# A change to a kernel

A Trainium2 kernel in raw Bass. Each change is traced through the code before it is run; then its result is given, and at the end why.

## The inputs

The reference program's inputs, by name, type and shape:

~~~text
x: float32 [12500, 256]
src: int32 [200000]
dst: int32 [200000]
edge_weight: float32 [200000]
L0_gnn_W: float32 [2, 4, 256, 32]
L0_gnn_b: float32 [2, 4, 32]
L0_gnn_att: float32 [1, 4, 64]
L0_gnn_scale: float32 [2, 4, 32]
L0_gnn_offset: float32 [2, 4, 32]
L1_gnn_W_msg: float32 [512, 256]
L1_gnn_b_msg: float32 [256]
L1_gnn_W_upd: float32 [512, 256]
L1_gnn_b_upd: float32 [256]
L1_gnn_gamma: float32 [256]
L1_gnn_beta: float32 [256]
~~~

## The kernel

This version passes the check below. Parts that the changes do not touch are left out, as marked.

~~~python
import concourse.bass as bass
from concourse import mybir
from contextlib import ExitStack
f32 = mybir.dt.float32
i32 = mybir.dt.int32
bf16 = mybir.dt.bfloat16
f16 = mybir.dt.float16
ALU = mybir.AluOpType
ACT = mybir.ActivationFunctionType
AX = mybir.AxisListType
N = 12500
E = 200000
NT = 98
NP = 49
LASTR = N - 97 * 128
NROW = NT * 128
# ... lines 17 to 20 left out
PERT = 17
LASTC = 12
NCH = 97 * PERT + LASTC
NG = -(-NCH // 4)
NC = 13
NH = 7
BL = 3
NB = 108
# ... lines 29 to 36 left out
PIECE = 5
NQ = 4
# ... lines 39 to 49 left out
C_ID, C_IO, C_LT, C_PID, C_TIL, C_DUMP, C_LIM = 0, 128, 256, 384, 385, 398, 400
# ... lines 51 to 71 left out
U_EDGE = {"u0": 13, "u1": 12}
U_ROOT = 2 + 16
U_NORM = 7 + U_ROOT
U_X1 = 11 + U_ROOT + U_NORM
U_MID = U_X1 + 2
U_FIN = 5 + 2 * U_NORM
TABS = [(kind, c0, min(c0 + 4, NC)) for kind in range(2) for c0 in range(0, NC, 4)]
# ... lines 79 to 87 stand in the diff
SHARED.update({"g_" + n: ("b_" + m, 2 * NP) for n, m in (("n1", "nm"), ("b1", "bn"), ("a1", "ag"))})
SHARED.update({f"f_g{g + 4}": (f"e_g{g}", 16 * ((NGA - g + 3) // 4)) for g in range(4)})
SHARED.update({"e_" + n: ("s_" + m, NB) for n, m in (("d", "val"), ("u", "u"), ("oh", "q"), ("it", "c"), ("mk", "oc"), ("ix", "od"), ("ti", "df"))})
# ... lines 91 to 97 stand in the diff
            e.wait_ge(sem, v)
    else:
        e.wait_ge(sem, v)
def drive(e, total, u, body, head=1, tail=0):
# ... lines 102 to 112 left out
            yield j, g - 8 * j
def tile_of(n):
    return min(n // PERT, NT - 1)
LAST_ROW = [min(2 * PERT * (p + 1), NCH) - 1 for p in range(NP)]
# ... lines 117 to 124 stand in the diff
    for p in range(NP):
        start, per = hurry.get(p, (steps, 1))
        for o in range(steps):
            g = first[p] + (o if o < start else start + (o - start) // per)
            at.setdefault(g, []).append((p, o))
# ... lines 130 to 136 stand in the diff
    return max(0, tile_of(min(4 * j + 3, NCH - 1)) // 2 + 1 - QL)
def dense(g, at):
    return at.get(g, ())
def sorting(body):
# ... lines 141 to 146 left out
def halves(g):
    return min(2 * g, -(-NCH // 2))
def gate(e, s):
    e.sem_inc(s, 1)
def known(j, *conditions):
    return isinstance(j, int) and any(f(j) for f in conditions)
def gnn(nc, x, xT, src, dst, ew, srcB, dstB, ewB, dst0, W0, b0, att, scale, offset, Wm, bm, Wu, bu, gam, bet, cst, out):
    ctx = ExitStack()
    with ctx:
# ... lines 156 to 158 left out
        def S(name):
            name = SHARED[name][0] if name in SHARED else name
            if name not in sems:
                sems[name] = ctx.enter_context(nc.semaphore("q_" + name))
            return sems[name]
        def base(name):
            return SHARED[name][1] if name in SHARED else 0
        def waitn(e, name, v):
            if not isinstance(v, int) or v > 0:
                e.wait_ge(S(name), v + base(name))
# ... lines 169 to 183 left out
        d_p = dram("d_p", (NROW, 256))
# ... lines 185 to 188 left out
        big = sb("big", [128, NT + 1, 256])
# ... lines 190 to 195 left out
        ident = c[:, C_ID:C_ID + 128]
# ... lines 197 to 207 left out
        wm = sb("wm", [128, 2, 512])
        wut = sb("wut", [128, 2, 256])
        bbt = sb("bbt", [128, 256])
        def carve(buf, start=0):
            at = [start]
            def take(*shape):
                n = 1
                for s in shape:
                    n *= s
                v = buf[:, at[0]:at[0] + n]
                at[0] += n
                assert at[0] <= buf.shape[1], at[0]
                if len(shape) == 1:
                    return v
                names = "abcd"[:len(shape)]
                return v.rearrange(f"p ({' '.join(names)}) -> p {' '.join(names)}",
                                   **{k: s for k, s in zip(names, shape)})
            return take
        PS = [ctx.enter_context(nc.psum_tensor(f"ps{i}", [128, 512], f32)) for i in range(8)]
# ... lines 227 to 232 left out
        def q4(ap):
            return ap.rearrange("p (a b) -> p a b", a=4)
        def q2(ap):
            return ap.rearrange("p (a b) -> p a b", a=2)
# ... lines 237 to 244 left out
        take = carve(scr[:, :])
# ... lines 246 to 248 left out
        flat = big[:, :, :].rearrange("p a b -> p (a b)")
        take = carve(flat)
# ... lines 251 to 270 left out
        take = carve(flat, 9856)
# ... lines 272 to 276 left out
        take = carve(flat)
# ... lines 278 to 281 left out
        take = carve(flat, 256)
# ... lines 283 to 286 left out
        take = carve(tabs[:, :])
# ... lines 288 to 290 left out
        take = carve(scr[:, :])
# ... lines 292 to 304 left out
        take = carve(A)
        padi = take(128).bitcast(i32)
        before = take(100)
        diag = take(100)
        thr, first, rows, part, lower, flag, wide, wlr = (take(1) for _ in range(8))
# ... lines 310 to 330 left out
        take = carve(A)
# ... lines 332 to 343 left out
        def FS(j):
            return q2(PS[1 + j % 2][:, 0:256])
        def SD(j):
            return PS[1 + j % 2][:, 256:264]
# ... lines 348 to 358 stand in the diff
        take = carve(scr[:, 0:4096])
        SW.append(take(PIECE, 256))
        OHW = [take(PIECE, 128) for _ in range(3)]
        IT = [take(128) for _ in range(3)]
        TI = take(NT, NQ).bitcast(i32)
        XR = scr[:, 4096:4608].rearrange("p (a b) -> p a b", a=2)
# ... lines 365 to 372 stand in the diff
        GM, BB = attb[:, :], scb[:, :]
        take = carve(big[:, :, :].rearrange("p a b -> p (a b)"))
        uS = take(1600).bitcast(i32)
        uD = take(1600).bitcast(i32)
# ... lines 377 to 388 left out
        def sm(g, a, n):
            return small[:, g % 4, a:a + n]
# ... lines 391 to 399 left out
        def done(j, last, lag=0):
            return isinstance(j, int) and not 0 <= j - lag < last
        def AC(p):
            return q2(PS[4 + p % 2][:, :])
# ... lines 404 to 427 left out
        def _(e):
# ... lines 429 to 471 left out
            e.dma_start(wm[:, :, 0:256], Wm[0:256, :].rearrange("(k p) n -> p k n", p=128)).then_inc(s_w, 16)
            e.dma_start(wm[:, :, 256:512], Wm[256:512, :].rearrange("(k p) n -> p k n", p=128)).then_inc(s_w, 16)
# ... lines 474 to 514 left out
            for g in range(E_END):
# ... lines 516 to 528 left out
                for p, o in dense(g, AT_B):
# ... lines 530 to 536 left out
                    if o == 17:
                        waitn(e, "b_pq", pq(p, 0) + 1)
                        e.dma_start(pair(d_p, p), PB).then_inc(S("b_s3"), 16)
# ... lines 540 to 549 left out
            def spread(n):
                waitn(e, "f_ot", BL * (n - 1))
                r0, r1 = 4 * BL * n, min(4 * BL * (n + 1), NS)
                e.dma_start(LBC[n % 2][:, 0:(r1 - r0) * 128], d_loc[r0:r1, :].rearrange("(o a) b -> o (a b)", o=1).to_broadcast([128, (r1 - r0) * 128]))\
                 .then_inc(S(f"f_l{n % 2}"), 16)
            spread(0)
            for g in range(F_END):
                if g % BL == 0 and BL * (g // BL + 1) < NG:
# ... lines 558 to 572 stand in the diff
                        else:
                            e.dma_start(out[p * 256:p * 256 + 128, :], UH[p % 3][:, 0, :]).then_inc(S(f"g_st{p % 3}"), 16)
                            e.dma_start(out[p * 256 + 128:N, :], UH[p % 3][0:LASTR, 1, :]).then_inc(S(f"g_st{p % 3}"), 16)
            finished(e)
        @block.gpsimd
        def _(e):
# ... lines 579 to 587 left out
            e.indirect_dma_start(out=row_i[0:NT + 1, :], out_offset=None, in_=dst.rearrange("(p c) -> p c", p=125),
# ... lines 589 to 592 left out
            def sort(j):
                q = j - 8
                if 0 <= q < NB:
# ... lines 596 to 598 left out
                    e.indirect_dma_start(out=FWN[q % 2], out_offset=None, in_=d_ts[0:256 * (k + 1), :],
# ... lines 600 to 612 left out
                if 0 <= q < NB:
# ... lines 614 to 622 left out
                    e.tensor_scalar(EQ[q % 2][L], EQ[q % 2][L], 0.0, None, ALU.is_equal).then_inc(S("s_eq"), 1)
# ... lines 624 to 626 left out
                if 0 <= j - 7 < 2 * NC:
                    k, cc = (j - 7) // NC, (j - 7) % NC
                    t, d = ((dstF, gD.bitcast(i32)), (srcF, gS.bitcast(i32)))[k]
                    e.indirect_dma_start(out=d[:, cc, :], out_offset=None, in_=t,
# ... lines 631 to 634 left out
            def gath0(g):
# ... lines 636 to 638 left out
                e.indirect_dma_start(out=GB[g % 4].rearrange("p a b -> p (a b)"), out_offset=None, in_=runs_m,
# ... lines 640 to 642 left out
            stored_own(e)
            stored_p(e)
            waitn(e, "e_d", NGA)
# ... lines 646 to 654 stand in the diff
                finished(e)
                for u, v in ((uS, src), (uD, dst), (uW, ew)):
                    e.dma_start(u[0:LS, :], v.rearrange("(p c) -> p c", p=LS)).then_inc(S("u_l"), 16)
                e.dma_start(wm[:, :, 0:256], Wm[0:256, :].rearrange("(k p) n -> p k n", p=128)).then_inc(S("u_l"), 16)
                e.dma_start(wm[:, :, 256:512], Wm[256:512, :].rearrange("(k p) n -> p k n", p=128)).then_inc(S("u_l"), 16)
# ... lines 660 to 665 left out
                def edges(name, tables, acc):
                    def one(j, g, i):
                        waitn(e, name + "v", j * U_EDGE[name] + U_KEYS[name])
                        go(e)
                        for t, k, o in tables:
                            e.indirect_dma_start(out=o[0:LS, :], out_offset=None, in_=t,
# ... lines 672 to 674 left out
                        e.indirect_dma_start(out=acc, out_offset=bass.IndirectOffsetOnAxis(ap=uix[0:LS, :], axis=0),
# ... lines 676 to 679 left out
                def middle(j, g, i):
# ... lines 681 to 690 left out
                    e.dma_start(d_p[bass.ds(j * 128, 128), :], vPQ[:, 0:256]).then_inc(S("u_s"), 16)
# ... lines 692 to 694 left out
                edges("u1", ((d_p, uk2, uG), (d_q, uki, uQ)), acc1)
# ... lines 696 to 713 left out
        def _(e):
# ... lines 715 to 718 left out
            e.activation(tfp[L], doubled(tileA[L]), ACT.Copy).then_inc(S("s_pc"), 1)
            e.wait_ge(S("s_inw"), 32)
            e.activation(payp[L, :, 3], doubled(wB[L]), ACT.Copy).then_inc(S("s_pc"), 1)
            e.activation(payp[L, :, 1], doubled(tileA[L]), ACT.Copy, scale=128.0).then_inc(S("s_pc"), 1)
            def parts(j):
                if j == 1:
                    e.wait_ge(S("s_wr"), 1)
                    e.activation(payp[L, :, 4], doubled(wB[L]), ACT.Copy).then_inc(S("s_pc"), 1)
                if j == 2:
                    e.wait_ge(S("s_prep"), P_NODE)
                    e.activation(payp[L, :, 2], doubled(srB[L]), ACT.Relu, bias=1.0).then_inc(S("s_pc"), 1)
                if j == 3:
                    e.wait_ge(S("s_prep"), P_DST)
                    e.activation(payp[L, :, 0], doubled(dsB[L].bitcast(f32)), ACT.Copy).then_inc(S("s_pc"), 1)
                    e.wait_ge(S("s_wr"), 2)
                    e.activation(payp[L, :, 5], doubled(wB[L]), ACT.Copy).then_inc(S("s_pc"), 1)
                if j in (38, 42):
# ... lines 736 to 739 left out
                    e.activation(grid(locT[:, 0:n * 128], 128), gD[:, h * NH:h * NH + n, :], ACT.Copy).then_inc(S("lt"), 1)
            def block(n):
# ... lines 742 to 744 left out
                if kind == 0:
                    e.activation(tabN[:, c0 * 32:c1 * 32, :], v, ACT.Copy, scale=-1.0).then_inc(s_At, 1)
                else:
                    e.activation(tabS[:, c0 * 32:c1 * 32, :], v, ACT.Copy).then_inc(s_At, 1)
            def evict(q, k):
# ... lines 750 to 752 left out
                e.activation(MSG[q % 2][:, c0:c1, 0:FW], grid(PS[6 + (NE * q + k) % 2][:, 0:(c1 - c0) * FW], FW), ACT.Copy).then_inc(S("s_ev"), 1)
            def upright(q, k):
                waitn(e, "s_tr", 4 * q + k + 1)
                waitn(e, "s_ex", NE * (q - 1))
                n = min(4, PC - 4 * k)
                e.activation(SELT[q % 2][:, 4 * k:4 * k + n, :], q4(PS[4 + k % 2][:, :])[:, 0:n, :], ACT.Copy).then_inc(S("s_sel"), 1)
            def sort(j):
                x, r, l, b = j - 9, j - 8, j - 1, j - 2
                q = j - 3 - LAG
                if 0 <= q < NP:
                    waitn(e, "a_gm", q + 1)
                    waitn(e, f"a_sp{q % 3}", 16 * (q // 3))
                    e.activation(SPL[q % 3][:, :, 0:FW], TS[q % 4], ACT.Copy).then_inc(S("a_hi"), 1)
                q = j - 4 - LAG
                if 0 <= q < NP:
                    waitn(e, "a_r", q + 1)
                    e.activation(SPL[q % 3][:, :, FW:2 * FW], RS, ACT.Copy).then_inc(S("a_m"), 1)
# ... lines 770 to 773 left out
                if 0 <= b < NB:
# ... lines 775 to 777 left out
                    e.activation(TOTS[b % 2][0:NT, :], PS[b % 2][0:NT, 128:256], ACT.Copy).then_inc(S("s_ts"), 1)
# ... lines 779 to 782 left out
                if 0 <= l < NB:
                    waitn(e, "s_L", l + 1)
                    waitn(e, "s_L2", l - 1)
                    e.activation(LB[l % 2], PS[l % 2][:, 0:NT], ACT.Copy).then_inc(S("s_lb"), 1)
                if 0 <= x < NB:
                    evict(x, 2)
                if 0 <= b < NB:
                    waitn(e, "s_L2", b + 1)
                    waitn(e, "s_pr", b - 1)
                    e.activation(LB2[b % 2][L], PS[b % 2][L, 256:256 + NT], ACT.Copy).then_inc(S("s_l2"), 1)
# ... lines 793 to 795 left out
                if 0 <= k < NP:
# ... lines 797 to 799 left out
                    e.activation(TS[k % 4][:, :, 0:128], q2(PS[3][:, 256:512]), ACT.Relu).then_inc(S("a_re"), 1)
# ... lines 801 to 807 left out
                if 0 <= q < NB:
# ... lines 809 to 811 left out
                    e.activation(DD[q % 2], v[:, 0, :].unsqueeze(2).to_broadcast([128, COLS, 2]), ACT.Copy).then_inc(S("s_pt"), 1)
                    waitn(e, "s_id", 3 * (q - 3))
                    e.activation(PT[q % 4], v[:, 1:NPART, :], ACT.Copy).then_inc(S("s_pt"), 1)
# ... lines 815 to 822 left out
            def weigh(g):
                waitn(e, f"e_g{g % 4}", 16 * (g // 4 + 1))
                waitn(e, "e_d", g - 2)
                for s in range(PIECE):
                    v = GB[g % 4][:, s, :]
                    a = e.activation(SW[g % 3][:, s, 0:128], v[:, 0:128], ACT.Copy, scale=v[:, FW + 1:FW + 2])
# ... lines 829 to 838 left out
            def own(j, o):
                if o == 1:
                    waitn(e, "d_mm", j + 1)
                    e.activation(FS(j), FS(j), ACT.Relu).then_inc(S("d_re"), 1)
# ... lines 843 to 846 left out
                if o == 7:
                    waitn(e, "d_var", j + 1)
                    e.activation(SD(j), sm(j % 2, 56, 8), ACT.Sqrt).then_inc(S("d_sq"), 1)
            def node(p, o):
# ... lines 851 to 867 left out
                if o == 14:
# ... lines 869 to 871 left out
                    e.activation(XT1, q4(PS[3][:, :]), ACT.Copy).then_inc(S("b_xt"), 1)
                if o == 16:
                    waitn(e, "b_s3", 16 * p)
                    waitn(e, "b_mm", pq(p, 0) + 1)
# ... lines 876 to 882 stand in the diff
                for j, o in owned(g):
                    own(j, o)
                for p, o in dense(g, AT_B):
                    node(p, o)
# ... lines 887 to 941 stand in the diff
        def _(e):
            e.wait_ge(s_pad, 4)
            e.wait_ge(s_A, A_M)
# ... lines 945 to 949 left out
            def block(n):
# ... lines 951 to 953 left out
                for cc in range(c0, c1):
                    v = (gD, gS)[kind][:, cc, :]
                    m = e.transpose(PS[7][:, (cc - c0) * 128:(cc - c0 + 1) * 128], v, ident)
# ... lines 957 to 965 left out
            def expand(q, k):
                c0, c1 = EVS[k]
                waitn(e, "s_ev", NE * q + k - 1)
                for cc in range(c0, c1):
                    for i in range(3):
                        m = e.matmul(PS[6 + (NE * q + k) % 2][:, (cc - c0) * FW:(cc - c0 + 1) * FW], SELT[q % 2][:, cc, :],
                                     FWN[q % 2][:, i * FW:(i + 1) * FW], start=(i == 0), stop=(i == 2))
                m.then_inc(S("s_ex"), 1)
            def turned(q, k):
                waitn(e, "s_sel", 4 * q + k - 1)
                for cc in range(min(4, PC - 4 * k)):
                    m = e.matmul(PS[4 + k % 2][:, cc * 128:(cc + 1) * 128], OHD[q % 2][:, 4 * k + cc, :], idb, start=True, stop=True)
                m.then_inc(S("s_tr"), 1)
            def sort(j):
                x, r, l, b, f, q = j - 9, j - 8, j - 1, j - 2, j - 4, j - 6
                if 0 <= x < NB:
                    waitn(e, f"s_fw{x % 2}", 16 * (x // 2 + 1))
                    waitn(e, "s_sel", 4 * (x + 1))
                    expand(x, 0)
# ... lines 985 to 991 left out
                if 0 <= x < NB:
                    expand(x, 1)
# ... lines 994 to 1001 left out
                if 0 <= x < NB:
                    expand(x, 2)
# ... lines 1004 to 1021 left out
                if 0 <= x < NB:
                    expand(x, 3)
# ... lines 1024 to 1052 left out
            e.matmul(PS[0][0:NB, 128:128 + NT], NPC[0:NT, :], ident[0:NT, 0:NT], start=True, stop=True).then_inc(S("ip"), 1)
# ... lines 1054 to 1082 left out
            def node(p, o):
                if o == 13:
                    waitn(e, "b_pq", pq(p, 0))
                    waitn(e, "b_xt", p)
                    waitn(e, "b_nm", 2 * (p + 1))
                    for b in range(2):
                        for k in range(2):
                            m = e.transpose(PS[3][:, (2 * b + k) * 128:(2 * b + k + 1) * 128], XN[:, b, k * 128:(k + 1) * 128], ident)
                    m.then_inc(S("b_tr"), 1)
                if o == 15 or (o == 17 and p < QL):
                    n = (o - 15) // 2
                    waitn(e, "b_xt", p + 1)
                    waitn(e, "b_pq", pq(p, n))
                    for b in range(2):
                        v = PS[3][:, b * 256:b * 256 + 256]
                        for k in range(2):
                            m = e.matmul(v, XT1[:, 2 * b + k, :], wm[:, k, n * 256:n * 256 + 256], start=(k == 0), stop=(n == k == 1))
# ... lines 1100 to 1102 left out
            def edge0(g):
# ... lines 1104 to 1113 left out
                for s in range(PIECE):
                    first, end = (i == s == 0), (i == NQ - 1 and s == PIECE - 1)
                    m = e.matmul(AC(p)[:, h, :], OHW[g % 3][:, s, :], SW[g % 3][:, s, :], start=first, stop=end)
                m.then_inc(S("e_d"), 1)
            for g in range(E_END):
                if g < NGA:
                    edge0(g)
                for j, o in owned(g):
                    own(j, o)
                for p, o in dense(g, AT_B):
# ... lines 1124 to 1163 stand in the diff
                    waitn(e, f"g_in{p % 2}", 16 * (p // 2 + 1))
                    for b in range(2):
                        v = PG[:, b * 256:(b + 1) * 256]
                        for k in range(2):
                            e.matmul(v, XTL[p % 2][:, 2 * b + k, :], wut[:, k, :], start=(k == 0), stop=False)
# ... lines 1169 to 1187 stand in the diff
                        waitn(e, name + "v", j * U_EDGE[name] + 1)
                        e.transpose(PS[0][0:LS, 0:LS], ukf[0:LS, :].to_broadcast([LS, LS]), ident[0:LS, 0:LS])\
                         .then_inc(S(name + "p"), 1)
                        waitn(e, name + "v", j * U_EDGE[name] + U_EDGE[name] - 1)
# ... lines 1192 to 1196 left out
                def middle(j, g, i):
                    waitn(e, "umv", j * U_MID + U_X1)
                    for k in range(2):
                        m = e.transpose(PS[2][:, k * 128:(k + 1) * 128], vN[:, k * 128:(k + 1) * 128], ident)
                    m.then_inc(S("ump"), 1)
                    waitn(e, "umv", j * U_MID + U_MID - 1)
                    for k in range(2):
                        e.matmul(PS[3][:, :], vT[:, k * 128:(k + 1) * 128], wm[:, k, :], start=(k == 0), stop=False)
# ... lines 1205 to 1208 left out
                def final(j, g, i):
                    waitn(e, "u_m", 32 * (NT + 1 + j))
                    for k in range(2):
                        e.transpose(PS[4][:, k * 128:(k + 1) * 128], vX[:, k * 128:(k + 1) * 128], ident)
                    for k in range(2):
                        m = e.transpose(PS[4][:, (2 + k) * 128:(3 + k) * 128], vA[:, k * 128:(k + 1) * 128], ident)
# ... lines 1215 to 1222 left out
        def _(e):
# ... lines 1224 to 1235 left out
            A1(e.tensor_scalar(thr, c[:, C_PID:C_PID + 1], 128.0, None, ALU.mult))
            P1(e.tensor_copy(utb, ltri))
            P1(e.tensor_copy(id16, ident))
            P1(e.tensor_copy(idb, ident))
            P1(e.tensor_scalar(sel, c[:, C_PID:C_PID + 1].to_broadcast([128, 128]), 127.0, None, ALU.is_equal))
# ... lines 1241 to 1243 left out
            P1(e.tensor_scalar(t5, c[:, C_PID:C_PID + 1], float(PIECE), None, ALU.mult))
# ... lines 1245 to 1255 left out
            A1(e.tensor_copy(first[0:125, :], dst_i[0:125, 0:1]))
            A1(e.tensor_scalar(before[0:125, :], c[0:125, C_IO:C_IO + 100], 128.0, first[0:125, :], ALU.mult, ALU.is_gt))
# ... lines 1258 to 1324 left out
            def sort(j):
# ... lines 1326 to 1334 left out
                if j < NB:
                    waitn(e, "s_L", j - 3)
                    waitn(e, "s_pr", j - 3)
                    e.tensor_tensor(twos(OHS[j % 4][L]), iotaH[L, :].rearrange("p (n t) -> p n t", t=2).unsqueeze(1).to_broadcast(b49),
                                    tfp[L, j * COLS:(j + 1) * COLS, :].unsqueeze(2).to_broadcast(b49), ALU.is_equal).then_inc(S("s_oh"), 1)
# ... lines 1340 to 1351 left out
                if 0 <= d < NB:
                    waitn(e, "s_pt", 2 * d + 1)
                    waitn(e, "s_tr", 4 * (d - 1))
                    e.tensor_tensor(twos(OHD[d % 2]), iotaB.rearrange("p (n t) -> p n t", t=2).unsqueeze(1).to_broadcast(b128),
                                    DD[d % 2][:, 0:PC].unsqueeze(2).to_broadcast(b128), ALU.is_equal).then_inc(S("s_od"), 1)
# ... lines 1357 to 1360 left out
                if 0 <= q < NB:
# ... lines 1362 to 1366 left out
                    e.tensor_tensor(twos(OHR[q % 2][L]), iotaB[L, :].rearrange("p (n t) -> p n t", t=2).unsqueeze(1).to_broadcast(b64),
                                    QD[L].unsqueeze(2).to_broadcast(b64), ALU.is_equal).then_inc(S("s_or"), 1)
# ... lines 1369 to 1372 left out
                if 0 <= q < NB:
                    waitn(e, "s_c", q + 1)
                    waitn(e, "s_val", q)
                    e.tensor_tensor(twos(OHC[L]), ngc[L, :].rearrange("p (n t) -> p n t", t=2).unsqueeze(1).to_broadcast(b8),
                                    CD[L].unsqueeze(2).to_broadcast(b8), ALU.is_equal).then_inc(S("s_oc"), 1)
# ... lines 1378 to 1381 left out
                if 0 <= k < NP:
                    waitn(e, "a_gm", k - 3)
                    waitn(e, "a_u", k + 1)
                    e.tensor_reduce(bh(sm(k, 0, 8)), h4(UN), AX.X, ALU.add).then_inc(S("a_ar"), 1)
# ... lines 1386 to 1476 left out
            def ready(g):
# ... lines 1478 to 1481 left out
                e.tensor_tensor(OHW[g % 3], IT[t % 3].unsqueeze(1).to_broadcast(b5), v[:, :, FW].unsqueeze(2).to_broadcast(b5),
                                ALU.is_equal).then_inc(S("e_oh"), 1)
# ... lines 1484 to 1496 left out
            def own(j, o):
# ... lines 1498 to 1504 left out
                if o == 3:
                    waitn(e, "d_hs", j + 1)
                    e.tensor_scalar(sm(j % 2, 40, 8), so(j, 32, 8), 1.0 / 32, None, ALU.mult).then_inc(S("d_me"), 1)
                    waitn(e, "d_ar", j + 1)
                    e.tensor_scalar(sm(j % 2, 16, 8), so(j, 0, 8), 0.2, None, ALU.mult).then_inc(S("d_lk"), 1)
                if o == 4:
                    waitn(e, "d_lk", j + 1)
                    e.tensor_tensor(ats[:, 2 * j:2 * j + 2, :], bh(sm(j % 2, 16, 8)), bh(so(j, 0, 8)), ALU.max).then_inc(S("d_as"), 1)
# ... lines 1513 to 1515 left out
                if o == 6:
# ... lines 1517 to 1519 left out
                    e.tensor_scalar(sm(j % 2, 56, 8), so(j, 48, 8), 1.0 / 32, 1e-9, ALU.mult, ALU.add).then_inc(S("d_var"), 1)
                if o == 8:
                    waitn(e, "d_sq", j + 1)
                    e.reciprocal(sm(j % 2, 72, 8), SD(j)).then_inc(S("d_rc"), 1)
                    waitn(e, "d_rc", j + 1)
                    e.tensor_tensor(h4(FS(j)), h4(FS(j)), bh(sm(j % 2, 72, 8)).unsqueeze(3).to_broadcast(hb), ALU.mult).then_inc(S("d_z"), 1)
# ... lines 1526 to 1535 left out
            def node(p, o):
                acc = AC(p)
                if o == 0:
# ... lines 1539 to 1541 left out
                    e.tensor_tensor(h4(YB), h4(acc[:, :, 0:128]), ats[:, 2 * p:2 * p + 2, :].unsqueeze(3).to_broadcast(hb), ALU.mult)\
# ... lines 1543 to 1545 left out
                    e.tensor_tensor(VV, YB, acc[:, :, 128:256], ALU.add).then_inc(S("b_v"), 1)
# ... lines 1547 to 1571 left out
                if o == 8:
# ... lines 1573 to 1576 left out
                    for b in range(2):
                        e.bn_stats(sb2(p, 80 + 6 * b, 6), x1[:, b, :]).then_inc(S("b_bn"), 1)
# ... lines 1579 to 1601 left out
            waitn(e, "b_pq", pq(NP, 0))
            e.wait_ge(s_At, len(TABS))
            stored_b(e)
            def fits(j):
# ... lines 1606 to 1658 stand in the diff
            L = slice(0, LS)
            def slow():
                e.wait_ge(S("u_l"), 96)
                def counted(name, j, per):
                    at = [0]
                    def U(ins):
                        at[0] += 1
                        ins.then_inc(S(name), 1)
                        waitn(e, name, j * per + at[0])
                        go(e)
                    return U, at
# ... lines 1670 to 1677 left out
                def norm(U, buf, to, n, eps):
# ... lines 1679 to 1691 left out
                    U(e.tensor_tensor(heads(to), heads(vC), wide(v4), ALU.mult))
                def edges(name, key, other):
                    def one(j, g, i):
                        U, at = counted(name + "v", j, U_EDGE[name])
# ... lines 1696 to 1702 left out
                        assert at[0] == U_KEYS[name]
                        waitn(e, name + "p", 2 * j + 1)
                        go(e)
                        U(e.tensor_tensor(uE[L, 0:LS], PS[0][L, 0:LS], ukf[L].to_broadcast([LS, LS]), ALU.is_equal))
# ... lines 1707 to 1723 left out
                        assert at[0] == U_EDGE[name], at
                    looped(e, 1600, one)
                edges("u0", uS, uD)
                def middle(j, g, i):
                    U, at = counted("umv", j, U_MID)
# ... lines 1729 to 1757 left out
                def final(j, g, i):
                    U, at = counted("ufv", j, U_FIN)
# ... lines 1760 to 1816 left out
~~~

## The check

Each version is built for the chip and then run in the instruction-level simulator with its race detector on. The run must end, and the outputs must be finite and agree with the reference within bounds. A version can fail by a data race, a semaphore race, a deadlock, NaN or inf, wrong values, a read of memory that it has not written, or a refusal by the build. The simulator fills memory that was never written with NaN and refuses most reads of bytes that still belong to an earlier tile.

## Change 1, to the kernel above

~~~diff
--- before.py
+++ after.py
@@ -79,9 +79,9 @@
 SHARED = {"b_" + n: ("s_" + m, NB) for n, m in (("hs", "oh"), ("me", "pr"), ("mm", "rk"), ("rc", "L"), ("rv", "F"), ("s2", "lb"), ("sc", "eq"),
                                                 ("sq", "or"), ("var", "tot"), ("xc", "ts"), ("z", "L2"), ("y", "l2"))}
 SHARED.update({"d_xt" + g: ("a_xt" + g, 16 * (13 if g == "0" else 12)) for g in "012"})
-SHARED.update({"f_" + n: ("d_" + m, NP) for n, m in (("oh", "ar"), ("m", "hs"), ("acc", "me"), ("ag", "xc"), ("qe", "rv"),
+SHARED.update({"f_" + n: ("d_" + m, NP) for n, m in (("oh", "ar"), ("m", "hs"), ("acc", "me"), ("pe", "rv"),
                                                      ("ot", "s2"), ("re", "sc"), ("sq", "z"))})
-SHARED.update({"g_" + n: ("d_" + m, NP) for n, m in (("re", "re"), ("at", "lk"), ("tr", "u"), ("mm", "mm"), ("sq", "sq"), ("add", "x"),
+SHARED.update({"g_" + n: ("d_" + m, NP) for n, m in (("re", "re"), ("at", "lk"), ("sq", "sq"), ("add", "x"),
                                                      ("r1", "rc"), ("v1", "var"))})
 SHARED.update({"g_gm": ("a_gm", NP)})
 SHARED.update({"g_" + n: ("b_" + n, NP) for n in ("rn", "sr", "r2", "v2")})
@@ -91,7 +91,7 @@
 SHARED.update({"u0v": ("s_id", 3 * NB), "u1v": ("s_pt", 2 * NB), "ufv": ("s_cn", NB), "u0g": ("s_fw0", 8 * NB), "u1g": ("s_fw1", 8 * NB)})
 SHARED.update({"ump": ("u0p", 2 * 1600), "u1p": ("s_val", NB + NGA), "ufp": ("ip", 3), "umv": ("tb", T_DONE), "u_w": ("u_l", 96)})
 SHARED.update({"b_tr": ("a_mm", NP), "b_xt": ("a_hi", NP), "b_x": ("a_lo", NP), "b_xb": ("a_r", NP), "b_pq": ("a_m", NP)})
-SHARED.update({"g_qm": ("s_tr", 4 * NB), "g_qc": ("s_sel", 4 * NB), "g_xq": ("tab", 16 * 8)})
+SHARED.update({"g_qc": ("s_sel", 4 * NB), "g_xq": ("tab", 16 * 8)})
 def wait(e, sem, v):
     if isinstance(v, int):
         if v > 0:
@@ -117,8 +117,9 @@
 FIRST_B = [8 * p + 12 for p in range(NP)]
 B_STEPS = 22
 E_END = FIRST_B[NP - 1] + B_STEPS
-FIRST_F = [n // 4 + 3 for n in LAST_ROW]
-F_STEPS = 19
+SKEW = 4
+FIRST_F = [n // 4 + SKEW for n in LAST_ROW]
+F_STEPS = 21
 F_END = FIRST_F[NP - 1] + F_STEPS
 def placed(first, steps, hurry):
     at = {}
@@ -130,7 +131,16 @@
     return at
 AT_B = placed(FIRST_B, B_STEPS, {NP - 5: (14, 2), NP - 4: (8, 2), NP - 3: (0, 2), NP - 2: (0, 3)})
 QL = 4
-AT_F = placed(FIRST_F, F_STEPS, {NP - 4: (8, 2), NP - 3: (0, 2), NP - 2: (0, 3)})
+QR = 6
+GR = 16
+AT_F = placed(FIRST_F, F_STEPS, {NP - 2: (10, 2)})
+O_TR, O_MM, O_Q = 3, 6, 9
+def tiles_at(g):
+    return [t for t in range(NT) if (min(PERT * (t + 1), NCH) - 1) // 4 + SKEW == g]
+def signals():
+    busy = [g < NG + SKEW or any(o in (O_TR, O_MM) or (o == O_Q and p + QL < NP) for p, o in AT_F.get(g, ())) for g in range(F_END)]
+    return [sum(busy[:g + 1]) for g in range(F_END)]
+PE_STEP = signals()
 def pq(p, n):
     return p + min(p, QL) + n
 def ahead(j):
@@ -348,11 +358,9 @@
         def so(g, a, n):
             return PS[0][:, 128 + 80 * (g % 4) + a:128 + 80 * (g % 4) + a + n]
         take = carve(A)
-        G1 = [take(4, 256) for _ in range(8)]
         OH1 = [take(4, 128) for _ in range(4)]
         LBC = [b16(take(BL * 256)) for _ in range(2)]
         take = carve(scr[:, 0:4096])
-        OT1 = [take(4, 128) for _ in range(2)]
         UH = [take(2, 256) for _ in range(3)]
         AT = take(4, 128)
         XTL = [take(4, 128) for _ in range(2)]
@@ -365,8 +373,13 @@
         XTQ = q4(w0[:, :, :].rearrange("p a b -> p (a b)"))
         def turn(H, ring):
             return ring[H % len(ring)]
-        QB = PS[0:3] + PS[5:7]
-        SB = PS[3:5]
+        QB = PS[0:3] + PS[4:7]
+        SB = PS[3]
+        take = carve(flat)
+        QP = [take(2, 256) for _ in range(QR)]
+        SM = [take(2, 256) for _ in range(2)]
+        G1 = [take(4, 256) for _ in range(GR)]
+        OT1 = [take(4, 128) for _ in range(4)]
         PG = PS[7]
         WU = q4(wm[:, :, :].rearrange("p a b -> p (a b)"))
         WUB = wm[:, :, 0:256]
@@ -558,15 +571,18 @@
                     spread(g // BL + 1)
                 for p, o in dense(g, AT_F):
                     if o == 0:
-                        waitn(e, "g_mm", p - 1)
+                        if p >= 2:
+                            waitn(e, "f_pe", PE_STEP[FIRST_F[p - 2] + O_MM])
                         e.dma_start(XTL[p % 2].rearrange("p a b -> p (a b)"), d_y[p * 128:(p + 1) * 128, :]).then_inc(S(f"g_in{p % 2}"), 16)
+                    if o == 2:
                         if p + QL < NP:
-                            waitn(e, "g_qm", p)
+                            if p >= 1:
+                                waitn(e, "f_pe", PE_STEP[FIRST_F[p - 1] + O_Q])
                             e.dma_start(XTQ.rearrange("p a b -> p (a b)"), d_y[(p + QL) * 128:(p + QL + 1) * 128, :]).then_inc(S("g_xq"), 16)
-                    if o == 8:
+                    if o == 10:
                         waitn(e, "g_add", p)
                         e.dma_start(XR, pair(d_x1, p)).then_inc(S("g_x"), 16)
-                    if o == 18:
+                    if o == 20:
                         waitn(e, "g_n2", 2 * (p + 1))
                         if p < NP - 1:
                             e.dma_start(pair(out, p), UH[p % 3]).then_inc(S(f"g_st{p % 3}"), 16)
@@ -646,9 +662,11 @@
             waitn(e, "d_x", NP)
             e.wait_ge(s_At, len(TABS))
             def gath(j, g, i):
-                waitn(e, "f_ag", 2 * (j - 7))
+                waitn(e, "f_m", 2 * (j - 7))
+                if j >= GR:
+                    waitn(e, "f_pe", PE_STEP[j - GR + SKEW])
                 for k in range(min(4, NCH - 4 * j)):
-                    e.indirect_dma_start(out=G1[j % 8][:, k, :], out_offset=None, in_=d_p,
+                    e.indirect_dma_start(out=G1[j % GR][:, k, :], out_offset=None, in_=d_p,
                                          in_offset=bass.IndirectOffsetOnAxis(ap=tabS[:, j, k:k + 1], axis=0)).then_inc(S(f"f_g{j % 8}"), 16)
             drive(e, NG, 4, gath)
             def slow():
@@ -876,7 +894,7 @@
                     e.activation(PB, q2(PS[3][:, :]), ACT.Copy).then_inc(S("b_pq"), 1)
                 if o == 18 and p < QL:
                     waitn(e, "b_mm", pq(p, 1) + 1)
-                    e.activation(big[:, 2 * p:2 * p + 2, :], q2(PS[3][:, :]), ACT.Copy).then_inc(S("b_pq"), 1)
+                    e.activation(QP[p], q2(PS[3][:, :]), ACT.Copy).then_inc(S("b_pq"), 1)
             for g in range(E_END):
                 if g < NGA:
                     edge0(g)
@@ -887,55 +905,61 @@
             stored_b(e)
             e.wait_ge(s_At, len(TABS))
             def onehot(j):
-                waitn(e, "f_ag", 2 * (j - 3))
+                if j >= 4:
+                    waitn(e, "f_pe", PE_STEP[j - 4 + SKEW])
                 for k in range(min(4, NCH - 4 * j)):
                     s = e.activation(OH1[j % 4][:, k, :], iota, ACT.Square, bias=tabN[:, j, k:k + 1])
                 s.then_inc(S("f_sq"), 1)
                 waitn(e, "f_sq", j + 1)
                 v = OH1[j % 4][:, 0:min(4, NCH - 4 * j), :]
                 e.activation(v, v, ACT.Relu, scale=-1.0, bias=1.0).then_inc(S("f_oh"), 1)
-            onehot(0)
+            def summed(t, g):
+                if t >= 4:
+                    waitn(e, "f_pe", PE_STEP[FIRST_F[t // 2 - 2] + O_TR])
+                waitn(e, "f_pe", PE_STEP[g])
+                e.activation(SM[t // 2 % 2][:, t % 2, :], SB[:, t % 2 * 256:t % 2 * 256 + 256], ACT.Copy).then_inc(S("g_sc"), 1)
             def node1(p, o):
                 u = UH[p % 3]
-                if o == 0:
-                    waitn(e, "f_ag", LAST_ROW[p] // 2 + 1)
-                    e.activation(big[:, 2 * p:2 * p + 2, :], q2(SB[p % 2][:, :]), ACT.Copy).then_inc(S("g_sc"), 1)
-                if o == 2:
-                    waitn(e, "g_mm", p)
-                    waitn(e, "g_tr", p + 1)
+                if o == O_TR:
+                    if p >= 1:
+                        waitn(e, "f_pe", PE_STEP[FIRST_F[p - 1] + O_MM])
+                    waitn(e, "f_pe", PE_STEP[FIRST_F[p] + O_TR])
                     e.activation(AT, q4(PG[:, :]), ACT.Copy).then_inc(S("g_at"), 1)
-                if o == 4:
+                if o == O_MM:
                     waitn(e, f"g_st{p % 3}", 16 * (p // 3))
-                    waitn(e, "g_mm", p + 1)
+                    waitn(e, "f_pe", PE_STEP[FIRST_F[p] + O_MM])
                     e.activation(u, q2(PG[:, :]), ACT.Relu).then_inc(S("g_re"), 1)
-                if o == 8:
+                if o == O_Q and p + QL < NP:
+                    if p + QL >= QR:
+                        waitn(e, "f_pe", PE_STEP[LAST_ROW[p + QL - QR] // 4])
+                    waitn(e, "f_pe", PE_STEP[FIRST_F[p] + O_Q])
+                    e.activation(QP[(p + QL) % QR], q2(PG[:, :]), ACT.Copy).then_inc(S("g_qc"), 1)
+                if o == 10:
                     waitn(e, "g_v1", p + 1)
                     e.activation(sm(p, 100, 2), sm(p, 98, 2), ACT.Sqrt).then_inc(S("g_sq"), 1)
-                    q = p + QL
-                    if q < NP:
-                        waitn(e, "g_qm", p + 1)
-                        e.activation(big[:, 2 * q:2 * q + 2, :], q2(PG[:, :]), ACT.Copy).then_inc(S("g_qc"), 1)
-                if o == 10:
+                if o == 12:
                     waitn(e, "g_a1", 2 * (p + 1))
                     waitn(e, "g_rn", p + 1)
                     for b in range(2):
                         e.activation(u[:, b, :], u[:, b, :], ACT.Identity,
                                      bias=sm(p, 104 + b, 1), scale=sm(p, 102 + b, 1)).then_inc(S("g_n1"), 1)
-                if o == 15:
+                if o == 17:
                     waitn(e, "g_v2", p + 1)
                     e.activation(sm(p, 50, 2), sm(p, 48, 2), ACT.Sqrt).then_inc(S("g_sr"), 1)
-                if o == 17:
+                if o == 19:
                     waitn(e, "g_rm", p + 1)
                     for b in range(2):
                         e.activation(u[:, b, :], u[:, b, :], ACT.Identity,
                                      bias=sm(p, 54 + b, 1), scale=sm(p, 52 + b, 1)).then_inc(S("g_n2"), 1)
             for g in range(F_END):
-                if g + 1 < NG:
-                    onehot(g + 1)
+                if 1 <= g < NG + 1:
+                    onehot(g - 1)
+                for t in tiles_at(g):
+                    summed(t, g)
                 for p, o in dense(g, AT_F):
                     node1(p, o)
                 if g < NG:
-                    v = G1[g % 8][:, 0:min(4, NCH - 4 * g), :]
+                    v = G1[g % GR][:, 0:min(4, NCH - 4 * g), :]
                     waitn(e, "f_m", halves(g + 1))
                     e.activation(v, v, ACT.Relu).then_inc(S("f_re"), 1)
         @block.tensor
@@ -1124,40 +1148,35 @@
                     node(p, o)
             waitn(e, "b_pq", pq(NP, 0))
             e.wait_ge(s_At, len(TABS))
-            def edge1(j):
-                if 2 <= j < NG + 2:
-                    waitn(e, "f_re", j - 1)
-                    waitn(e, "f_oh", j - 1)
-                    for n in range(4 * (j - 2), min(4 * (j - 1), NCH)):
-                        t, k = tile_of(n), n % 4
-                        first, end = (n == PERT * t), (n == NCH - 1 or tile_of(n + 1) > t)
-                        if first and t % 2 == 0:
-                            waitn(e, "g_sc", t // 2 - 1)
-                        m = e.matmul(SB[t // 2 % 2][:, t % 2 * 256:t % 2 * 256 + 256], OH1[(j - 2) % 4][:, k, :],
-                                     G1[(j - 2) % 8][:, k, :], start=first, stop=end)
-                        if n % 2 == 1 or n == NCH - 1:
-                            m.then_inc(S("f_ag"), 1)
-                if j < NG:
-                    waitn(e, "f_ot", j + 1)
-                    waitn(e, "g_qc", ahead(j))
-                    for n in range(4 * j, min(4 * j + 4, NCH)):
-                        k, H = n % 4, n // 2
-                        if n % 2 == 0:
-                            waitn(e, "f_m", H - 4)
-                        m = e.matmul(turn(H, QB)[:, n % 2 * 256:n % 2 * 256 + 256], OT1[j % 2][:, k, :],
-                                     big[:, tile_of(n), :], start=True, stop=True)
-                        if n % 2 == 1 or n == NCH - 1:
-                            m.then_inc(S("f_qe"), 1)
+            def sums(j):
+                waitn(e, "f_re", j + 1)
+                waitn(e, "f_oh", j + 1)
+                for n in range(4 * j, min(4 * j + 4, NCH)):
+                    t, k = tile_of(n), n % 4
+                    first, end = (n == PERT * t), (n == NCH - 1 or tile_of(n + 1) > t)
+                    if first:
+                        waitn(e, "g_sc", t - 1)
+                    m = e.matmul(SB[:, t % 2 * 256:t % 2 * 256 + 256], OH1[j % 4][:, k, :], G1[j % GR][:, k, :], start=first, stop=end)
+                return m
+            def expand(j):
+                waitn(e, "f_ot", j + 1)
+                waitn(e, "g_qc", ahead(j))
+                for n in range(4 * j, min(4 * j + 4, NCH)):
+                    k, H, t = n % 4, n // 2, tile_of(n)
+                    if n % 2 == 0:
+                        waitn(e, "f_m", H - len(QB) + 1)
+                    m = e.matmul(turn(H, QB)[:, n % 2 * 256:n % 2 * 256 + 256], OT1[j % 4][:, k, :], QP[t // 2 % QR][:, t % 2, :],
+                                 start=True, stop=True)
+                return m
             def node1(p, o):
-                if o == 1:
+                if o == O_TR:
+                    waitn(e, "g_qc", min(p, NP - QL))
                     waitn(e, "g_re", p)
-                    waitn(e, "g_qc", min(p, NP - QL))
-                    waitn(e, "g_sc", p + 1)
+                    waitn(e, "g_sc", 2 * p + 2)
                     for b in range(2):
                         for k in range(2):
-                            m = e.transpose(PG[:, (2 * b + k) * 128:(2 * b + k + 1) * 128], big[:, 2 * p + b, k * 128:(k + 1) * 128], ident)
-                    m.then_inc(S("g_tr"), 1)
-                if o == 3:
+                            m = e.transpose(PG[:, (2 * b + k) * 128:(2 * b + k + 1) * 128], SM[p % 2][:, b, k * 128:(k + 1) * 128], ident)
+                if o == O_MM:
                     waitn(e, "g_at", p + 1)
                     if p == 0:
                         e.wait_ge(s_w, 16 * 8)
@@ -1169,19 +1188,24 @@
                         for k in range(2):
                             e.matmul(v, AT[:, 2 * b + k, :], WUB[:, k, :], start=False, stop=False)
                         m = bias(v, 2)
-                    m.then_inc(S("g_mm"), 1)
-                if o in (6, 7) and p + QL < NP:
-                    b = o - 6
+                if o == O_Q:
                     waitn(e, "g_re", p + 1)
                     waitn(e, "g_xq", 16 * (p + 1))
-                    for k in range(2):
-                        m = e.matmul(PG[:, b * 256:(b + 1) * 256], XTQ[:, 2 * b + k, :], wm[:, k, 256:512], start=(k == 0), stop=(k == 1))
-                    if b == 1:
-                        m.then_inc(S("g_qm"), 1)
+                    for b in range(2):
+                        for k in range(2):
+                            m = e.matmul(PG[:, b * 256:(b + 1) * 256], XTQ[:, 2 * b + k, :], wm[:, k, 256:512], start=(k == 0), stop=(k == 1))
+                return m
             for g in range(F_END):
-                edge1(g)
+                last = None
+                if 0 <= g - SKEW < NG:
+                    last = sums(g - SKEW)
                 for p, o in dense(g, AT_F):
-                    node1(p, o)
+                    if o in (O_TR, O_MM) or (o == O_Q and p + QL < NP):
+                        last = node1(p, o)
+                if g < NG:
+                    last = expand(g)
+                if last is not None:
+                    last.then_inc(S("f_pe"), 1)
             def slow():
                 def edges(name):
                     def one(j, g, i):
@@ -1606,53 +1630,55 @@
                 b = j // BL
                 if j % BL == 0:
                     waitn(e, f"f_l{b % 2}", 16 * (b // 2 + 1))
-                waitn(e, "f_qe", 2 * (j - 1))
-                e.tensor_scalar(OT1[j % 2].rearrange("p a b -> p (a b)"), LBC[b % 2][:, (j % BL) * 512:(j % BL + 1) * 512], c[:, C_PID:C_PID + 1], None, ALU.is_equal)\
+                if j >= 4:
+                    waitn(e, "f_pe", PE_STEP[j - 4])
+                e.tensor_scalar(OT1[j % 4].rearrange("p a b -> p (a b)"), LBC[b % 2][:, (j % BL) * 512:(j % BL + 1) * 512], c[:, C_PID:C_PID + 1], None, ALU.is_equal)\
                  .then_inc(S("f_ot"), 1)
             fits(0)
+            fits(1)
             def message(j):
                 if j < NG:
                     n = min(4, NCH - 4 * j)
                     waitn(e, f"f_g{j % 8}", 64 * (j // 8) + 16 * n)
+                    waitn(e, "f_pe", PE_STEP[j])
                     for h in range(0, n, 2):
                         w = min(2, n - h)
                         H = 2 * j + h // 2
-                        waitn(e, "f_qe", H + 1)
-                        v = G1[j % 8][:, h:h + w, :]
+                        v = G1[j % GR][:, h:h + w, :]
                         e.tensor_tensor(v, v, q2(turn(H, QB)[:, :])[:, 0:w, :], ALU.add).then_inc(S("f_m"), 1)
             def node1(p, o):
                 u = UH[p % 3]
-                if o in (6, 13):
-                    waitn(e, "g_re" if o == 6 else "g_add", p + 1)
+                if o in (8, 15):
+                    waitn(e, "g_re" if o == 8 else "g_add", p + 1)
                     for b in range(2):
-                        e.bn_stats(sm(p, 80 + 6 * b if o == 6 else 6 * b, 6), u[:, b, :]).then_inc(S("g_b1" if o == 6 else "g_b2"), 1)
-                if o in (7, 14):
-                    at, frm, to, n = (92, 80, 98, "1") if o == 7 else (12, 0, 48, "2")
+                        e.bn_stats(sm(p, 80 + 6 * b if o == 8 else 6 * b, 6), u[:, b, :]).then_inc(S("g_b1" if o == 8 else "g_b2"), 1)
+                if o in (9, 16):
+                    at, frm, to, n = (92, 80, 98, "1") if o == 9 else (12, 0, 48, "2")
                     waitn(e, "g_b" + n, 2 * (p + 1))
                     for b in range(2):
                         e.bn_aggr(sm(p, at + 2 * b, 2), sm(p, frm + 6 * b, 6)).then_inc(S("g_a" + n), 1)
                     waitn(e, "g_a" + n, 2 * (p + 1))
                     e.tensor_scalar(sm(p, to, 2), sm(p, at, 4).rearrange("p (b t) -> p b t", t=2)[:, :, 1], 1e-5, None,
                                     ALU.add).then_inc(S("g_v" + n), 1)
-                if o in (9, 16):
-                    at, sq, rc, rn, names = (92, 100, 102, 104, ("g_sq", "g_r1", "g_rn")) if o == 9 else (12, 50, 52, 54, ("g_sr", "g_r2", "g_rm"))
+                if o in (11, 18):
+                    at, sq, rc, rn, names = (92, 100, 102, 104, ("g_sq", "g_r1", "g_rn")) if o == 11 else (12, 50, 52, 54, ("g_sr", "g_r2", "g_rm"))
                     waitn(e, names[0], p + 1)
                     e.reciprocal(sm(p, rc, 2), sm(p, sq, 2)).then_inc(S(names[1]), 1)
                     waitn(e, names[1], p + 1)
                     e.scalar_tensor_tensor(sm(p, rn, 2), sm(p, at, 4).rearrange("p (b t) -> p b t", t=2)[:, :, 0], -1.0,
                                            sm(p, rc, 2), ALU.mult, ALU.mult).then_inc(S(names[2]), 1)
-                if o == 11:
+                if o == 13:
                     if p == 0:
                         e.wait_ge(s_w, 16 * 8)
                     waitn(e, "g_n1", 2 * (p + 1))
                     e.tensor_tensor(u, u, bc2(GM), ALU.mult).then_inc(S("g_gm"), 1)
-                if o == 12:
+                if o == 14:
                     e.wait_ge(S("g_x"), 16 * (p + 1))
                     waitn(e, "g_gm", p + 1)
                     e.tensor_tensor(u, u, XR, ALU.add).then_inc(S("g_add"), 1)
             for g in range(F_END):
-                if g + 1 < NG:
-                    fits(g + 1)
+                if g + 2 < NG:
+                    fits(g + 2)
                 for p, o in dense(g, AT_F):
                     node1(p, o)
                 message(g)
~~~

### Trace

1. The diff, hunk by hunk.
- SHARED: `f_ag`, `f_qe`, `g_tr`, `g_mm`, `g_qm` go; `f_pe` takes `d_rv` with base NP.
- Schedule: SKEW 4, F_STEPS 21, QR 6, GR 16, `tiles_at`, `signals`, `PE_STEP`.
- Buffers: G1 (16 slots), OT1 (4), QP (6) and SM (2) are carved from `flat`. OH1 and LBC move down in A; UH, AT and XTL move down in scr. QB is PS0, 1, 2, 4, 5, 6; SB is PS3 alone.
- Sync: guards for XTL and XTQ become `f_pe`; later steps shift by two.
- GpSimd: `gath` uses ring 16 with two waits.
- Scalar: QP[p] replaces big; `onehot` runs a step later; `summed` copies each tile half to SM.
- Tensor: `edge1` splits into `sums` and `expand`, with one `f_pe` increment per step.
- Vector: `fits` runs two ahead; `message` waits on `f_pe`.

2. Constants and space. NCH = 97·17+12 = 1661 and NG = 416. LAST_ROW[0] = 33, so FIRST_F starts 12, 20, 29, 37. The last is 1660//4+4 = 419, so F_END = 440. `flat` has 99·256 = 25344 floats; QP 3072, SM 1024, G1 16384 and OT1 2048 total 22528, which fits. The scr carve needs 1536+512+1024 = 3072 of 4096.

3. Does the number of `f_pe` increments match PE_STEP? `busy` holds for g < 420. The tensor loop issues `expand` for g = 0..415 and `sums` for g = 4..419, so `last` is set there. Later only O_TR and O_MM of p = 48 remain, at 422 and 425. The test in `signals` and the test before `node1` are the same expression. The count matches, and matmuls complete in order, so the last instruction's increment covers the step.

4. G1 ring. `gath(j)` waits `f_m` 2(j-7), so message j-8 has consumed the previous count of `f_g{j % 8}`. For j = 16 it also waits PE_STEP[4], the step of `sums(0)`, the last reader of slot 0. For j = 415 it waits PE_STEP[403], which holds `sums(399)`; 399 % 16 = 415 % 16 = 15. The ring and the semaphore reuse both close.

5. OT1, OH1, QB. `fits(4)` waits PE_STEP[0], the step of `expand(0)`. `onehot(4)` waits PE_STEP[4], the step of `sums(0)`. `expand` at H = 6 waits `f_m` 1, so bank PS0 of H = 0 has been read. `message(g)` waits PE_STEP[g]. All four accesses are ordered.

6. Can the steps block one another? `expand(g)` needs `f_ot` g+1, made by Vector at step g-2, and `f_m` 2g-4, which message g-3 completes. `sums(g-4)` needs `f_re` and `f_oh` g-3, from Scalar steps g-4 and g-3. Vector step g-2 starts after message g-3, which needs PE_STEP[g-3]. Every dependency points to an earlier step, so this core has no cycle. At the sync engine, step F+20 blocks on `g_n2` from Scalar step F+19; spread has then reached chunk (F+20)//3+1, enough for the rows that Vector needs. No deadlock here.

7. QP and PG. Pair P is made at FIRST_F[P-4]+9, about 8.5P-12, before its first `expand` at about 8.5P. For P = 6 the write of QP[0] waits PE_STEP[33//4], the last `expand` of pair 0. O_TR waits `g_qc` and `g_re`, Scalar writes AT after the previous O_MM, and O_Q waits `g_re` p+1. PG is ordered.

8. Tail. Pair 47 starts at 411; with (10, 2), o = 10, 11 fall at 421, 12, 13 at 422, and 20 at 426. Vector's o = 13 waits `g_n1` from Scalar's o = 12 in the same step, and Scalar's o = 17 waits Vector's o = 16. Both producers stand earlier in their queues. Pair 48's load at 419 waits for O_MM of 46 at 409. This also closes.

9. PS3. The write is `m = e.matmul(SB[:, t % 2 * 256:t % 2 * 256 + 256], ...)`; the read is `summed`, which copies the same range to SM. Same half: tile t waits `g_sc` t-1, so `summed(t-2)` has read that half. Groups open one after another, so the bank-wide clearing of bits by `start` harms no open partial sum. The bytes are safe.

10. Are the two halves of PS3 kept apart in time? Tile 0 ends at n = 16, in row 4, PE step 8. In that same step n = 17 starts tile 1 in the other half, with `waitn(e, "g_sc", 0)`, which is empty. Scalar's `summed(0, 8)` waits PE_STEP[8] and then reads PS3 columns 0..255. PE step 9 calls `sums(5)`, which writes n = 20..23 into columns 256..511 of PS3. It waits `f_re` 6 and `f_oh` 6; Scalar does relu 5 at step 5 and `onehot(5)` at step 6, both before `summed(0, 8)`. PE has no wait on `g_sc` 1 until n = 34. So PE write and Scalar read of one bank are unordered on all partitions.

11. Is that legal when the columns differ? The Trainium skill's page "PSUM — Partial Sum Buffer" says two engines on one bank and quadrant at once collide even on disjoint columns, and asks for a guard by bank. The replaced code avoided this: SB was PS3 and PS4, and Scalar read SB[p % 2] while the next pair filled the other bank. In the new code the overlap recurs at nearly every tile end: tile 1 ends at n = 33, row 8, step 12, and `sums(9)` at step 13 writes the other half meanwhile.

12. Does the sort phase already share banks? `LB2` is read from PS[b % 2][L, 256:...] while `LB` uses columns 0..NT of the same pair of banks. The tensor lines that would order these are left out, so this neither proves nor excludes a tolerated overlap.

13. Moved buffers. QP[0..3] stand where big[:, 2p] stood. The early users of `flat` above 4096 and of A at 2048 (new LBC) have their carves left out, as are the bodies of `stored_p` and `stored_b`; no finding rests on them.

14. Weighing. Counts, rings and the order of steps hold. The one printed fault is the unguarded PS3 bank, met first at PE step 9 against `summed(0, 8)`. The likely failure is a data race of the bank-conflict kind; a pass remains possible if disjoint columns are accepted.

Verdict before the run: it fails with a data race (chance of passing: 47 in 100).

### Result

The version failed with a data race.

~~~text
PsumBankConflict: PSUM bank conflict (core 0): Activation READ(ps3) and the earlier PE WRITE(ps3) both use PSUM bank 3, partitions 0-31, and nothing orders them: the earlier instruction is PE instruction #16036 and engine Activation is only synchronized with PE instructions through #16024.
Prior Instruction I-46911 :  PE Matmult out=[dt.float32@ps3_set+256:[[512, 128], [1, 256]]] in=[dt.float32@big_set+11008:[[25344, 128], [1, 256]], dt.float32@arena_set+1408:[[12160, 128], [1, 128]]] start_tensor_calc=False stop_tensor_calc=False tile_size=(128, 128) tile_position=(0, 0) 
Current Instruction I-21791 : ACT Activation wait:S[q_d_rv]>=58 out=[dt.float32@big_set+3072:[[25344, 128], [1, 256]]] in=[dt.float32@ps3_set:[[512, 128], [1, 256]], 0, 1, 0] func=ActivationFunctionType.Copy  update:S[q_g_sc]++1
~~~

## Trying a fix

Step 10 found it: the wait for 58 is NP plus `PE_STEP[8]`, in `summed(0, 8)`. PE #16036 is row 6's n = 27 (11008, 1408), twelve matmuls past #16024, writing columns from 256. Put adjacent tiles in separate banks; waiting for `g_sc` inside the shared step would deadlock.

~~~diff
--- before.py
+++ after.py
@@ -374,6 +374,6 @@
         def turn(H, ring):
             return ring[H % len(ring)]
-        QB = PS[0:3] + PS[4:7]
-        SB = PS[3]
+        QB = PS[0:3] + PS[5:7]
+        SB = PS[3:5]
         take = carve(flat)
         QP = [take(2, 256) for _ in range(QR)]
@@ -918,5 +918,5 @@
                     waitn(e, "f_pe", PE_STEP[FIRST_F[t // 2 - 2] + O_TR])
                 waitn(e, "f_pe", PE_STEP[g])
-                e.activation(SM[t // 2 % 2][:, t % 2, :], SB[:, t % 2 * 256:t % 2 * 256 + 256], ACT.Copy).then_inc(S("g_sc"), 1)
+                e.activation(SM[t // 2 % 2][:, t % 2, :], SB[t % 2][:, 0:256], ACT.Copy).then_inc(S("g_sc"), 1)
             def node1(p, o):
                 u = UH[p % 3]
@@ -1157,5 +1157,5 @@
                     if first:
                         waitn(e, "g_sc", t - 1)
-                    m = e.matmul(SB[:, t % 2 * 256:t % 2 * 256 + 256], OH1[j % 4][:, k, :], G1[j % GR][:, k, :], start=first, stop=end)
+                    m = e.matmul(SB[t % 2][:, 0:256], OH1[j % 4][:, k, :], G1[j % GR][:, k, :], start=first, stop=end)
                 return m
             def expand(j):
~~~

Tile t now waits for `summed(t-2)`, the last reader of its own bank, while `summed(t-1)` reads the other. `QB` shrinks to five banks; `len(QB)` turns the guard into H - 4, so `expand(g)` needs only the first half of message g-2, still an earlier step. No count or space total changes. The remaining risk is a fault later in the run, in the moved buffers or the tail, which this stop hid. Chance of passing: 77 in 100.

The patched version passed the check.

The pass confirms step 10's cause: with alternating banks, no read of a finished tile shares a bank with the matmuls of the next. That cures the fault; nothing was run on a chip. The price is the sixth `QB` bank, so `expand` waits one half message later than the change intended. The three hunks work together, and none was tested alone.

## Why change 1 failed

A PSUM bank within a quadrant, not an address, is the unit of conflict; the rule comes from the Trainium skill's page "PSUM — Partial Sum Buffer". Before the change, pairs alternated over two banks, and `waitn(e, "g_sc", t // 2 - 1)` guarded the reuse. The page measures a TensorE write against a ScalarE read at disjoint columns as an error, with colliding reads mostly wrong, so such an overlap in time on a chip can corrupt the sums (not run).

The trace in hindsight. Steps 10 and 11 decided it. The message names a write of step 10, not the n = 20..23 of step 9; those are unordered too, so the cause stands.

Step 6 is false in "Every dependency points to an earlier step": `message(g)` waits `PE_STEP[g]`, the same step; the absence of a cycle survives. Step 7's "about 8.5P-12" should be about 8.5P-13: pair 4 is made at 12 + 9 = 21. Step 1's "`onehot` runs a step later" is also wrong: `onehot(j)` moved from step j-1 to step j+1, two steps, which does not touch the cause.

Step 12 drew nothing from left-out lines, and step 13 left the moved buffers open. The patched version keeps those carves and passes, so the simulator finds no fault in them. The message settles step 14's doubt whether disjoint columns are accepted.

To carry over. When two accumulators move from alternating PSUM banks into halves of one bank, check every evacuating read against the matmuls filling the other half, and either order every such pair that shares a bank and a quadrant, or keep the two in separate banks.
